# A change to a kernel

A Trainium2 kernel in raw Bass. Each change is traced through the code before it is run; then its result is given, and at the end why.

## The inputs

The reference program's inputs, by name, type and shape:

~~~text
x: float32 [8, 256, 128]
ctx_1024: float32 [8, 256, 128]
L0_attn_W_qkv: float32 [384, 128]
L0_attn_b_qkv: float32 [384]
L0_attn_W_out: float32 [128, 128]
L0_attn_b_out: float32 [128]
L0_xattn_Wq: float32 [128, 128]
L0_xattn_bq: float32 [128]
L0_xattn_Wk: float32 [128, 128]
L0_xattn_bk: float32 [128]
L0_xattn_Wv: float32 [128, 128]
L0_xattn_bv: float32 [128]
L0_ffn_scores: float32 [512, 8]
L0_ffn_expert_weights: float32 [512, 2]
L0_ffn_top_experts: int32 [512, 2]
L0_ffn_w1: float32 [128, 1024]
L0_ffn_w2: float32 [1024, 128]
L1_attn_W_qkv: float32 [384, 128]
L1_attn_b_qkv: float32 [384]
L1_xattn_Wq: float32 [128, 128]
L1_xattn_bq: float32 [128]
L1_xattn_Wk: float32 [128, 128]
L1_xattn_bk: float32 [128]
L1_xattn_Wv: float32 [128, 128]
L1_xattn_bv: float32 [128]
L1_xattn_Wo: float32 [128, 128]
L1_xattn_bo: float32 [128]
L1_ffn_routing_token: float32 [128]
L1_ffn_gamma_l: float32 [128]
L1_ffn_w1_l: float32 [64, 128]
L1_ffn_b1_l: float32 [64]
L1_ffn_w2_l: float32 [128, 64]
L1_ffn_b2_l: float32 [128]
L1_ffn_gamma_h: float32 [128]
L1_ffn_w1_h: float32 [512, 128]
L1_ffn_b1_h: float32 [512]
L1_ffn_w2_h: float32 [128, 512]
L1_ffn_b2_h: float32 [128]
~~~

## The kernel

This version passes the check below. Parts that the changes do not touch are left out, as marked.

~~~python
import concourse.bass as bass
from concourse import mybir
from contextlib import ExitStack
import numpy as np
fp32 = mybir.dt.float32
bf16 = mybir.dt.bfloat16
int32 = mybir.dt.int32
ALU = mybir.AluOpType
ACT = mybir.ActivationFunctionType
AX = mybir.AxisListType
B, S, D = 8, 256, 128
P = 128
NT = S // P
H, DH = 16, 8
HP = H // 2
ROWS = P // 2
MAXROW = ROWS - 2
UW = DH + 1
# ... lines 19 to 23 left out
L = 4
FT = 4
NF = 8
# ... lines 27 to 33 left out
RANKED = 5
# ... lines 35 to 44 stand in the diff
        def sb(name, shape, dt=fp32):
# ... lines 46 to 50 left out
        x_all = sb("x_all", [P, B * NT, D])
        ctxT = sb("ctxT", [P, B * S])
        ident = sb("ident", [P, P])
        ident_bf = sb("ident_bf", [P, P], bf16)
        minus_half = sb("minus_half", [P, FT])
        one_rows = sb("one_rows", [2, S], bf16)
        w_att = sb("w_att", [P, L, 4, D])
        b_qkv = sb("b_qkv", [P, L, 3])
        bv_cols = sb("bv_cols", [P, 2, P])
        b_vo = sb("b_vo", [P, L, 2, D])
# ... lines 61 to 65 left out
        qkf = sb("qkf", [P, 2, 2, S])
        rest = sb("rest", [P, 2, S])
        parts = sb("parts", [P, 2, 2, 3, S], bf16)
        stack = sb("stack", [P, 3, 2, HP, S], bf16)
# ... lines 70 to 72 left out
        negmax = sb("negmax", [P, 2, NT, H], bf16)
        maxrow = sb("maxrow", [DH, 2, 2, S], bf16)
# ... lines 75 to 78 left out
        oT = sb("oT", [P, 2, S])
        k_ctx = sb("k_ctx", [P, B * S])
        v_ctx = sb("v_ctx", [P, B, NT, D])
        v_one = sb("v_one", [P, 2, NT, D])
# ... lines 83 to 85 left out
        probT1 = sb("probT1", [P, 2, NT * S])
# ... lines 87 to 92 left out
        f_xn = sb("f_xn", [P, FT, D])
        f_xnT = sb("f_xnT", [P, FT * P])
        f_hT = probT[:, :, :, :].rearrange("p h t q -> p (h t q)").rearrange("p (f q) -> p f q", f=NF)
        f_w1 = sb("f_w1", [P, NF, P])
        f_w2 = sb("f_w2", [P, NF, D])
        f_ew = sb("f_ew", [P, FT, 2])
        f_wsum = sb("f_wsum", [P, FT])
# ... lines 100 to 144 left out
        s1_ps = [ps(f"s1_ps{i}", [P, NT, S]) for i in range(3)]
        s2_ps = [ps(f"s2_ps{i}", [P, NT, S]) for i in range(2)]
        pv_ps = [ps("pv_ps", [P, 2, S]), s1_ps[2]]
# ... lines 148 to 153 stand in the diff
        kv_psum, kv_copied, v_ctx_ready = sem("kv_psum"), sem("kv_copied"), sem("v_ctx_ready")
# ... lines 155 to 159 left out
        xnT_psum, xnT_ready, qk_psum, qk_ready = sem("xnT_psum"), sem("xnT_ready"), sem("qk_psum"), sem("qk_ready")
        part1_ready, rest_ready, parts_ready = sem("part1_ready"), sem("rest_ready"), sem("parts_ready")
        v_psum, v_ready = sem("v_psum"), sem("v_ready")
        bv_ready, fold_psum, bias_folded = sem("bv_ready"), sem("fold_psum"), sem("bias_folded")
        stacked, first_keys = [sem(f"stacked{i}") for i in range(3)], sem("first_keys")
        s1_psum, max_ready, maxT_psum, maxT_ready = sem("s1_psum"), sem("max_ready"), sem("maxT_psum"), sem("maxT_ready")
# ... lines 166 to 169 left out
        biased, x_ready = sem("biased"), sem("x_ready")
        causal_step = sem("causal_step")
        sc_psum, mask_step, negmax1_ready, bias_ready, prob_ready = (
            sem("sc_psum"), sem("mask_step"), sem("negmax1_ready"), sem("bias_ready"), sem("prob_ready"))
        probT_psum, probT_ready, o1_psum, inv1_ready, x_mid = (
            sem("probT_psum"), sem("probT_ready"), sem("o1_psum"), sem("inv1_ready"), sem("x_mid"))
        f_in, f_stats_ready, f_mv_ready, f_rstd_ready, f_xn_ready = (
            sem("f_in"), sem("f_stats_ready"), sem("f_mv_ready"), sem("f_rstd_ready"), sem("f_xn_ready"))
        f_xnT_psum, f_xnT_ready, f_h_psum, f_h_ready, f_y_psum, f_wsum_ready, f_x = (
            sem("f_xnT_psum"), sem("f_xnT_ready"), sem("f_h_psum"), sem("f_h_ready"), sem("f_y_psum"), sem("f_wsum_ready"), sem("f_x"))
# ... lines 180 to 193 left out
        def wait_stacked(eng, n):
            if n == 0:
                eng.wait_ge(first_keys, STACKED // 2)
# ... lines 197 to 202 stand in the diff
            if lo == B and lo + AHEAD_C <= i + 3 < lo + B:
# ... lines 204 to 229 stand in the diff
        def max_head(h):
# ... lines 231 to 251 stand in the diff
        @block.sync
        def _(sp):
            def load_x(c):
                tiles = slice(4 * c, 4 * c + 4)
# ... lines 256 to 310 left out
        def _(pool):
# ... lines 312 to 325 left out
            def rstd_step_(n):
                u = n % 2
                pool.wait_ge(mv_ready, NT * (n + 1))
                pool.tensor_scalar(rstd[:, u, :], mv[:, u, :, 1], EPS, None, ALU.add).then_inc(rstd_step, 1)
                pool.wait_ge(rstd_step, n + 1)
# ... lines 331 to 337 stand in the diff
                pool.tensor_tensor(x2, x2, b_vo[:, l, 1:2, :].broadcast_to([P, NT, D]), ALU.add).then_inc(biased, 1)
# ... lines 339 to 388 left out
            def f_rstd_step():
                pool.wait_ge(f_mv_ready, FT)
                pool.tensor_scalar(f_rstd[:, :], f_mv[:, :, 1], EPS, None, ALU.add).then_inc(f_rstd_ready, 1)
                pool.wait_ge(f_rstd_ready, 1)
                pool.tensor_tensor(f_rstd[:, :], f_rstd[:, :], minus_half[:, :], ALU.pow).then_inc(f_rstd_ready, 1)
# ... lines 394 to 402 stand in the diff
                        rstd_step_(0)
# ... lines 404 to 431 left out
        def _(act):
            def exps(n, h):
# ... lines 434 to 437 left out
                act.activation(probT[:, c % 8], s2_ps[c % 2][:, :, :], ACT.Exp, scale=DH ** -0.5).then_inc(exp_ready, 1)
            def xnT_copy(n):
# ... lines 440 to 446 stand in the diff
                act.activation(xnT[:, n % 2, :], bank[:, 0, :], ACT.Copy).then_inc(xnT_ready, 1)
# ... lines 448 to 462 stand in the diff
                               bias=b_qkv[:, 1, 1:2]).then_inc(kv_copied, 1)
                act.activation(v_ctx[:, b].rearrange("p t d -> p (t d)"), s2_ps[b % 2][:, 1, :], ACT.Copy).then_inc(kv_copied, 1)
            def max_copy(n, hf):
# ... lines 466 to 472 stand in the diff
                act.dma_start(max_rows(s3, 0)[:, HP // 2 * hf:HP // 2 * (hf + 1), :], maxrow[:, u, hf, :]).then_inc(max_in[s3][hf], 16)
            def u_copy(n):
                act.wait_ge(pv_psum, NG * n + NG)
                if n >= 2:
                    act.wait_ge(u_psum, n - 1)
                act.activation(uT[:, n % 2], pv_ps[0][:, :, :], ACT.Copy).then_inc(uT_ready, 1)
# ... lines 479 to 501 left out
            def oT_copy(n):
                act.wait_ge(oT_psum, n + 1)
                if n >= 2:
# ... lines 505 to 521 stand in the diff
                act.activation(probT1[:, r % 2, 0:w], s2_ps[r % 2][:, :, :].rearrange("p t q -> p (t q)")[:, 0:w],
# ... lines 523 to 529 stand in the diff
                    act.activation(f_hT[:, f, :], s2_ps[f % 2][:, :, :].rearrange("p t q -> p (t q)"),
                                   ACT.Gelu_apprx_tanh).then_inc(f_h_ready, 1)
# ... lines 532 to 535 left out
            load_ctx(0)
# ... lines 537 to 579 stand in the diff
                        for _ in range(KV_AT.get(i, ()).count(h)):
# ... lines 581 to 627 left out
        def _(dve):
            dve.memset(one_rows[:, :], 1.0).then_inc(ones_ready, 1)
            def prepare_v_aug(slots, count):
                dve.memset(v_aug[:, slots].rearrange("p s t h d -> p (s t h d)"), 0.0).then_inc(v_aug_ready, 1)
                dve.wait_ge(v_aug_ready, count + 1)
# ... lines 633 to 649 stand in the diff
                    dve.wait_ge(stats_ready, NT * n + k + 1)
# ... lines 651 to 667 left out
            def fold_bias(e):
# ... lines 669 to 671 left out
                dve.tensor_tensor(b_out, bank, b_out, ALU.add).then_inc(bias_folded, 1)
            def row_max(n, h):
                c = H * n + h
# ... lines 675 to 681 stand in the diff
                dve.wait_ge(u_psum, n + 1)
# ... lines 683 to 690 left out
            def residual(n):
                dve.wait_ge(y_psum, n + 1)
                dve.wait_ge(biased, n + 1)
# ... lines 694 to 715 stand in the diff
                                      negate=True).then_inc(negmax1_ready, 1)
# ... lines 717 to 720 left out
                if r >= 2:
                    dve.wait_ge(prob_ready, NT * (r - 1))
# ... lines 723 to 729 stand in the diff
                dve.wait_ge(o1_psum, r + 1)
                for k in range(NT):
                    i = dve.scalar_tensor_tensor(out=x_all[:, first + k, :], in0=out_ps[:, k * D:(k + 1) * D],
                                                 scalar=den_inv1[:, r % 2, k:k + 1], in1=x_all[:, first + k, :],
# ... lines 734 to 740 stand in the diff
                for k in range(FT):
                    dve.bn_aggr(f_mv[:, k, :], f_stats[:, k, :]).then_inc(f_mv_ready, 1)
            def f_apply():
                dve.wait_ge(f_rstd_ready, 2)
                for k in range(FT):
                    dve.tensor_scalar(f_xn[:, k, :], x_all[:, k, :], f_mv[:, k, 0:1], f_rstd[:, k:k + 1],
                                      ALU.subtract, ALU.mult).then_inc(f_xn_ready, 1)
                dve.wait_ge(f_in, 48)
                dve.tensor_tensor(f_wsum[:, :], f_ew[:, :, 0], f_ew[:, :, 1], ALU.add).then_inc(f_wsum_ready, 1)
# ... lines 750 to 757 stand in the diff
                for k in range(NT):
                    dve.bn_stats(z_stats[:, b % 2, k, :], x_all[:, last_tiles(b).start + k, :]).then_inc(z_stats_ready, 1)
# ... lines 760 to 797 left out
# ... lines 798 to 828 stand in the diff
                    for h in range(H):
                        ln = x if lo else i + 3
                        if h == at(lo, 0, 1) and ln is not None and ln != 1:
                            ln_stats(ln)
                            if ln == 0:
# ... lines 834 to 839 stand in the diff
# ... lines 840 to 945 left out
        def _(pe):
            pe.wait_ge(pool_const, 4)
            def xn_transpose(n):
# ... lines 949 to 951 left out
                for k in range(NT):
# ... lines 953 to 959 stand in the diff
                i = pe.matmul(prep_ps[:, 0, :], w_att[:, l, 0, :], xnT[:, u, :], start=True, stop=True)
# ... lines 961 to 965 left out
            def kv_project(b):
# ... lines 967 to 972 left out
                first = S * b
                pe.matmul(s2_ps[b % 2][:, 0, :], w_att[:, 1, 1, :], ctxT[:, first:first + S], start=True, stop=True)
                for k in range(NT):
                    i = pe.matmul(s2_ps[b % 2][:, 1, k * D:(k + 1) * D], ctxT[:, first + k * P:first + (k + 1) * P], w_att[:, 1, 2, :],
# ... lines 977 to 983 stand in the diff
                    i = pe.matmul(bank[:, 0, k * D:(k + 1) * D], src, w_att[:, l, 2, :], start=True, stop=True)
                i.then_inc(v_psum, 1)
            def fold_matmul(e):
                bank = (out_ps[:, 0:D], prep_ps[:, 0, 0:D])[e]
                pe.wait_ge(bv_ready, 2)
                pe.matmul(bank, bv_cols[:, e, :], w_att[:, (0, 3)[e], 3, :], start=True, stop=True).then_inc(fold_psum, 1)
# ... lines 990 to 996 stand in the diff
                rows = slice(ROWS * (h % 2), ROWS * (h % 2) + MAXROW + 1)
                i = pe.matmul(s2_ps[c % 2][:, k, :], stack[rows, s3, 1, h // 2, k * P:(k + 1) * P], stack[rows, s3, 0, h // 2, :],
# ... lines 999 to 1001 left out
            def scores_for_max(n, h, k):
# ... lines 1003 to 1009 stand in the diff
            def both_scores(n, h, second, first):
                c, d = H * n + h, H * (n + 1) + h
# ... lines 1012 to 1042 left out
            def u_transpose(n):
# ... lines 1044 to 1049 stand in the diff
                        i = pe.transpose(out_ps[:, c:c + P], uT[:, n % 2, hf, k * P:(k + 1) * P], ident[:, :])
# ... lines 1051 to 1056 left out
            def xr_transpose(b):
                pe.wait_ge(xr_ready, b + 1)
                for k in range(NT):
                    i = pe.transpose(prep_ps[:, 0, k * P:(k + 1) * P], xr[:, b % 2, k, :], ident[:, :])
                i.then_inc(xrT_psum, 1)
# ... lines 1062 to 1068 stand in the diff
                pe.wait_ge(s_tok_ready, b + 1)
                if b == 0:
                    pe.wait_ge(max_ready, 2 * H * B)
# ... lines 1072 to 1081 left out
            def up(q, chunks=range(NC)):
                for f in chunks:
                    c = NC * q + f
                    if c >= 2:
# ... lines 1086 to 1106 stand in the diff
                bank = s2_ps[r % 2][:, :, :].rearrange("p t q -> p (t q)")
                for q, k, c in prob_tiles(n):
# ... lines 1109 to 1223 stand in the diff
                            prep_free = (maxT_ready, 2 * i + 2)
# ... lines 1225 to 1244 left out
                        if h == 10 and has(i + 1, lo):
                            if prep_free:
                                pe.wait_ge(*prep_free)
                            max_transpose(i + 1, 0)
                            prep_free = (maxT_ready, 2 * (i + 1) + 1)
# ... lines 1250 to 1256 stand in the diff
                            prep_free = (v_ready, v_count(x))
# ... lines 1258 to 1369 left out
~~~

## The check

Each version is built for the chip and then run in the instruction-level simulator with its race detector on. The run must end, and the outputs must be finite and agree with the reference within bounds. A version can fail by a data race, a semaphore race, a deadlock, NaN or inf, wrong values, a read of memory that it has not written, or a refusal by the build. The simulator fills memory that was never written with NaN and refuses most reads of bytes that still belong to an earlier tile. The race detector takes semaphore waits and drains, with what follows from them, as order. Queue order serves between TensorE's matmuls and transposes, except in the row-tile case below; on another engine it does not order a compute instruction's write after an earlier compute instruction's read, whatever the distance. It also counts as data races, when nothing orders them, two engines on one PSUM bank and 32-partition quadrant, reads included; two matmuls from different row tiles of one tiling mode into one bank and quadrant; and two Pool instructions in which different Q7 cores both read or both write the same 16 partitions, the cores being counted from each operand's start partition. A wait on an engine's compute instruction covers its earlier compute instructions. Most reads of SBUF or PSUM bytes last written under another tensor's name are refused, padding included.

## Change 1, to the kernel above

~~~diff
--- before.py
+++ after.py
@@ -35,10 +35,20 @@
 TOP = 80.0
 LN2 = float(np.log(2.0))
 KV_AT = {-2: (15, 15, 15), -1: (1, 4, 7, 10, 13)}
-FIRST = (0, 1, B)
+FIRST = (0, 1, B, B + 1, B + 2)
 AHEAD = 2
 AHEAD_C = 3
 SELF = (0, 2)
+CROSS, CAUSAL, LAST = 1, 2, 3
+MIDDLE = ((CROSS, 2), (CROSS, 0), (CROSS, 1), (CROSS, 3), (CROSS, 4), (CAUSAL, 2), (CROSS, 5), (CROSS, 6), (CROSS, 7), (CAUSAL, 3),
+          (LAST, 2), (CAUSAL, 4), (CAUSAL, 5), (CAUSAL, 6), (LAST, 3), (CAUSAL, 7), (LAST, 4), (CAUSAL, 0), (CAUSAL, 1))
+WORK = tuple((0, b) for b in range(B)) + MIDDLE + tuple((LAST, b) for b in (5, 6, 7, 0, 1))
+MID_END = B + len(MIDDLE)
+IS_MID = tuple(l in (CROSS, CAUSAL) for l, b in WORK)
+LAST_AT = tuple(n for n in range(len(WORK)) if WORK[n][0] == LAST)
+FFN_STEP = B + 11
+PEEK = {FFN_STEP: 8, FFN_STEP + 1: 2, FFN_STEP + 2: 2, FFN_STEP + 3: 2, FFN_STEP + 4: 2}
+PEEKED = FFN_STEP + 5
 def build(nc, t):
     ctx = ExitStack()
     with ctx:
@@ -148,6 +158,7 @@
         prep_ps = ps("prep_ps", [P, 2, S])
         out_ps = ps("out_ps", [P, 512])
         prep_bf = prep_ps[:, :, :].bitcast(bf16)
+        peek_bf = s1_ps[2][:, :, :].bitcast(bf16)
         x_in = [sem(f"x_in{i}") for i in range(4)]
         w_in, w_cross_in, w_rest_in, b_rest_in = sem("w_in"), sem("w_cross_in"), sem("w_rest_in"), sem("b_rest_in")
         ctx_in = [sem(f"ctx_in{i}") for i in range(2)]
@@ -197,6 +208,14 @@
             eng.wait_ge(stacked[n % 3], STACKED * (n // 3 + 1) - (STACKED // 2 if n % 3 == 0 else 0))
         def has(n, lo):
             return lo <= n < lo + B
+        def layer(n):
+            return WORK[n][0]
+        def batch(n):
+            return WORK[n][1]
+        def place_of(l, b):
+            return WORK.index((l, b))
+        def mid(n):
+            return sum(IS_MID[:n])
         def prepared(i, lo):
             if lo == 0 and i + 3 < B + AHEAD:
                 return i + 3
@@ -204,26 +223,28 @@
                 return item(i + 3)
             return None
         def v_count(n):
-            return n + 1 if n < B else max(B, n + 1 - B)
+            return sum(l != CROSS for l, b in WORK[:n + 1])
         def in_middle(n):
-            return B + AHEAD <= n < 3 * B + AHEAD_C
+            return B + AHEAD <= n < MID_END
         def ahead(i, d):
-            return [n for n in (i + d, i + d + 1) if n - i == d + (n >= 3 * B) and in_middle(n)]
-        FFN_STEP = B + 5
+            return [i + d] if in_middle(i + d) else []
         def at(lo, first, second):
             return second if lo else first
         def steps_of(lo):
-            return range(-3, B) if lo == 0 else range(B - 1, 2 * B)
+            return range(-3, B) if lo == 0 else range(B, 2 * B)
         def item(m):
-            return m if m < B else m + 2 * B
-        def batch(n):
-            return n % B if n < 2 * B else (n + FT // NT) % B
+            return m if m < B else LAST_AT[m - B]
         def tiles(n):
             return slice(NT * batch(n), NT * batch(n) + NT)
         def last_tiles(b):
-            return tiles(3 * B + b)
+            return tiles(LAST_AT[b])
         def many(n):
-            return n if n < B else n - 2 * B
+            return n if n < B else B + LAST_AT.index(n)
+        def first_bank(c):
+            return s1_ps[2] if H * B <= c < H * (B + 1) else s1_ps[c % 3]
+        def peeks(i):
+            first = sum(count for step, count in PEEK.items() if step < i)
+            return range(first, first + PEEK.get(i, 0))
         out_ps2 = out_ps[:, :].rearrange("p (t q) -> p t q", q=S)
         def max_column(h):
             return h // 8 * 8 + h % 2 * 4 + h // 2 % 4
@@ -231,21 +252,27 @@
             return h ^ 1
         def up_bank(c):
             return (s1_ps if c < NC else s2_ps)[c % 2][:, :, :].rearrange("p t q -> p (t q)")
+        def max_bank(n, hf):
+            return (peek_bf if n == B else prep_bf)[0:DH, hf if n == B else 0, :]
+        def experts_down(i):
+            return range(2 * (i - FFN_STEP) - 2, 2 * (i - FFN_STEP)) if 0 < i - FFN_STEP <= FT // 2 else range(0)
+        def expert_bank(k):
+            return out_ps[:, S + D * (k % 2):S + D * (k % 2 + 1)]
         def heavy_bank(b):
             return s1_ps[b % 2][:, 0, :].rearrange("p (t d) -> p t d", d=D)
         def light_bank(b):
             return (prep_ps, out_ps2)[b % 2][:, 0, :].rearrange("p (t d) -> p t d", d=D)
         def split(eng, m):
-            n, u = m, m % 2
+            n, u, w = m, m % 2, item(m) % 2
             eng.wait_ge(qk_ready, 2 * item(m) + 2)
             if m >= 1:
                 eng.wait_ge(parts_ready, m)
             if m >= 2:
                 wait_stacked(eng, m - 2)
-            eng.tensor_copy(parts[:, u, :, 0, :], qkf[:, u]).then_inc(part1_ready, 1)
+            eng.tensor_copy(parts[:, u, :, 0, :], qkf[:, w]).then_inc(part1_ready, 1)
             eng.wait_ge(part1_ready, n + 1)
-            eng.tensor_tensor(rest[:, :, :], qkf[:, u], parts[:, u, :, 0, :], ALU.subtract).then_inc(rest_ready, 1)
-            eng.tensor_tensor(parts[:, u, :, 1, :], qkf[:, u], parts[:, u, :, 0, :], ALU.subtract).then_inc(rest_ready, 1)
+            eng.tensor_tensor(rest[:, :, :], qkf[:, w], parts[:, u, :, 0, :], ALU.subtract).then_inc(rest_ready, 1)
+            eng.tensor_tensor(parts[:, u, :, 1, :], qkf[:, w], parts[:, u, :, 0, :], ALU.subtract).then_inc(rest_ready, 1)
             eng.wait_ge(rest_ready, 2 * n + 2)
             eng.tensor_tensor(parts[:, u, :, 2, :], rest[:, :, :], parts[:, u, :, 1, :], ALU.subtract).then_inc(parts_ready, 1)
             eng.wait_ge(parts_ready, n + 1)
@@ -331,7 +358,7 @@
                 pool.tensor_tensor(rstd[:, u, :], rstd[:, u, :], minus_half[:, 0:NT], ALU.pow).then_inc(rstd_ready, 1)
             def add_bias(m):
                 n = item(m)
-                l = n // B
+                l = layer(n)
                 pool.wait_ge(bias_folded, 1 if l == 0 else 2)
                 pool.wait_ge(xn_ready, n + 1)
                 x2 = x_all[:, tiles(n), :]
@@ -394,9 +421,9 @@
             for lo in MANY:
                 if lo == B:
                     mask_of_ranks()
-                    for n in range(B, 3 * B + AHEAD_C):
+                    for n in range(B, MID_END):
                         rstd_step_(n)
-                        if n == B + 6:
+                        if n == FFN_STEP:
                             f_rstd_step()
                 for n in range(lo, lo + B):
                     if n == 0:
@@ -440,7 +467,7 @@
                 bank = pv_ps[0] if in_middle(n) else prep_ps
                 act.wait_ge(xnT_psum, n + 1)
                 if n >= 2:
-                    if (n - 2) // B == 1:
+                    if layer(n - 2) == CROSS:
                         act.wait_ge(qk_psum, n - 1)
                     else:
                         act.wait_ge(v_psum, v_count(n - 2))
@@ -448,15 +475,15 @@
             def qk_copy(n):
                 act.wait_ge(qk_psum, n + 1)
                 if n >= 2:
-                    if B <= n - 2 < 3 * B:
-                        act.wait_ge(sc_psum, n - 2 - B + 1)
+                    if IS_MID[n - 2]:
+                        act.wait_ge(sc_psum, mid(n - 2) + 1)
                     else:
                         act.wait_ge(parts_ready, many(n - 2) + 1)
                 if n == 0:
                     act.wait_ge(w_in, 48)
-                for a in range(1 if n // B == 1 else 2):
+                for a in range(1 if layer(n) == CROSS else 2):
                     act.activation(qkf[:, n % 2, a, :], prep_ps[:, a, :], ACT.Identity,
-                                   bias=b_qkv[:, n // B, a:a + 1]).then_inc(qk_ready, 2 if n // B == 1 else 1)
+                                   bias=b_qkv[:, layer(n), a:a + 1]).then_inc(qk_ready, 2 if layer(n) == CROSS else 1)
             def kv_copy(b):
                 act.wait_ge(kv_psum, b + 1)
                 act.activation(k_ctx[:, S * b:S * b + S], s2_ps[b % 2][:, 0, :], ACT.Identity,
@@ -466,7 +493,7 @@
                 act.wait_ge(maxT_psum, 2 * n + hf + 1)
                 if n >= 2:
                     act.wait_ge(max_in[(n - 2) % 3][hf], 16 * ((n - 2) // 3 + 1))
-                act.activation(maxrow[:, n % 2, hf, :], prep_bf[0:DH, 0, 0:S], ACT.Copy).then_inc(maxT_ready, 1)
+                act.activation(maxrow[:, n % 2, hf, :], max_bank(n, hf)[:, 0:S], ACT.Copy).then_inc(maxT_ready, 1)
             def place_max(n, hf):
                 u, s3 = n % 2, n % 3
                 act.wait_ge(maxT_ready, 2 * n + hf + 1)
@@ -505,17 +532,17 @@
                     act.wait_ge(y_psum, n - 1)
                 act.activation(oT[:, n % 2, :], out_ps[:, 0:S], ACT.Copy).then_inc(oT_ready, 1)
             def softmax_exps(n):
-                r = n - B
+                r = mid(n)
                 act.wait_ge(bias_ready, r + 1)
                 if r >= 2:
                     act.wait_ge(probT_psum, r - 1)
                 for k in range(NT):
-                    w = P if n >= 2 * B and k == 0 else S
+                    w = P if layer(n) == CAUSAL and k == 0 else S
                     act.activation(prob[:, r % 2, k, 0:w], s1_ps[r % 2][:, k, 0:w], ACT.Exp, bias=negbias[:, r % 2, k:k + 1],
                                    scale=D ** -0.5, accum_out=den[:, r % 2, k:k + 1]).then_inc(prob_ready, 1)
             def probT_copy(n):
-                r = n - B
-                w = 3 * P if n >= 2 * B else 4 * P
+                r = mid(n)
+                w = 3 * P if layer(n) == CAUSAL else 4 * P
                 act.wait_ge(probT_psum, r + 1)
                 if r >= 2:
                     act.wait_ge(o1_psum, r - 1)
@@ -523,7 +550,7 @@
                                ACT.Copy).then_inc(probT_ready, 1)
             def f_xnT_copy():
                 act.wait_ge(f_xnT_psum, 1)
-                act.activation(f_xnT[:, :], prep_ps[:, :, :].rearrange("p t q -> p (t q)"), ACT.Copy).then_inc(f_xnT_ready, 1)
+                act.activation(f_xnT[:, :], pv_ps[1][:, :, :].rearrange("p t q -> p (t q)"), ACT.Copy).then_inc(f_xnT_ready, 1)
             def expert_gelus(first, end):
                 for f in range(first, end):
                     act.wait_ge(f_h_psum, f + 1)
@@ -537,43 +564,41 @@
             load_ctx(1)
             for lo in MANY:
                 if lo == B:
-                    for i in range(B, 3 * B + 1):
-                        expert = i == FFN_STEP
-                        if expert:
+                    for i in range(B, MID_END):
+                        if i > B and IS_MID[i - 1]:
                             probT_copy(i - 1)
+                        if i == B:
+                            u_copy(B - 1)
+                        if i == FFN_STEP:
+                            f_xnT_copy()
+                        for n in ahead(i, 1):
+                            qk_copy(n)
+                        if IS_MID[i]:
                             softmax_exps(i)
-                            f_xnT_copy()
-                            expert_gelus(0, 4)
-                            for n in ahead(i, 1):
-                                qk_copy(n)
-                            expert_gelus(4, 6)
-                            for n in ahead(i, 2):
-                                xnT_copy(n)
-                            expert_gelus(6, NF)
-                        else:
-                            if B <= i - 1 < 3 * B:
-                                probT_copy(i - 1)
-                            if i == B:
-                                u_copy(B - 1)
-                            for n in ahead(i, 1):
-                                qk_copy(n)
-                            if i < 3 * B:
-                                softmax_exps(i)
-                            for n in ahead(i, 2):
-                                xnT_copy(n)
-                            if i == B:
-                                oT_copy(B - 1)
+                        for n in ahead(i, 2):
+                            xnT_copy(n)
+                        if i == B:
+                            oT_copy(B - 1)
+                        if i == FFN_STEP:
+                            expert_gelus(0, NF)
+                        if i == PEEKED:
+                            act.wait_ge(maxT_psum, 2 * B + 2)
+                            for hf in range(2):
+                                max_copy(B, hf)
+                                place_max(B, hf)
                 kv_done = 0 if lo == 0 else B
                 for i in steps_of(lo):
                     x = prepared(i, lo)
                     for h in range(H):
                         if has(i, lo):
                             exps(i, h)
+                        if (i, h) == (B, 0):
+                            probT_copy(MID_END - 1)
                         if h == 1 and has(i - 1, lo):
                             u_copy(i - 1)
-                        if h == 3 and has(i, lo):
+                        if h == 3 and has(i, lo) and i != B:
                             max_copy(i, 1)
-                        if h == 4 and has(i, lo):
+                        if h == 4 and has(i, lo) and i != B:
                             place_max(i, 1)
                         if h == 3 and x is not None:
                             xnT_copy(x)
@@ -633,17 +658,17 @@
                 dve.memset(v_aug[:, slots, :, :, DH:DH + 1].rearrange("p s t h d -> p (s t h) d"), 1.0).then_inc(v_aug_ready, 1)
             prepare_v_aug(slice(0, 2), 0)
             def ln_stats(n):
-                u, l = n % 2, n // B
+                u, l = n % 2, layer(n)
                 if l == 0 and n % 2 == 0:
                     dve.wait_ge(x_in[n // 2], 16)
-                if l == 1:
-                    dve.wait_ge(x_ready, n - B + 1)
-                if l == 2:
-                    dve.wait_ge(x_mid, batch(n) + 1)
+                if l == CROSS:
+                    dve.wait_ge(x_ready, batch(n) + 1)
+                if l == CAUSAL:
+                    dve.wait_ge(x_mid, mid(place_of(CROSS, batch(n))) + 1)
                     if batch(n) < FT // NT:
                         dve.wait_ge(f_x, FT)
-                if l == 3:
-                    dve.wait_ge(x_mid, n - 2 * B + 1)
+                if l == LAST:
+                    dve.wait_ge(x_mid, mid(place_of(CAUSAL, batch(n))) + 1)
                 for k in range(NT):
                     dve.bn_stats(stats[:, u, k, :], x_all[:, tiles(n).start + k, :]).then_inc(stats_ready, 1)
                 for k in range(NT):
@@ -675,7 +700,7 @@
                 dve.wait_ge(s1_psum, c + 1)
                 if h == 0 and n >= 2:
                     dve.wait_ge(maxT_psum, 2 * (n - 1))
-                dve.tensor_reduce(negmax[:, n % 2, :, max_column(max_head(h))], s1_ps[c % 3][:, :, :], axis=AX.X, op=ALU.max,
+                dve.tensor_reduce(negmax[:, n % 2, :, max_column(max_head(h))], first_bank(c)[:, :, :], axis=AX.X, op=ALU.max,
                                   negate=True).then_inc(max_ready, 1)
             def normalise(n):
                 u = n % 2
@@ -694,22 +719,22 @@
                 x2 = x_all[:, tiles(item(n)), :]
                 dve.tensor_tensor(x2, out_ps[:, 0:S].rearrange("p (t d) -> p t d", d=D), x2, ALU.add).then_inc(x_ready, 1)
             def v_copy_one(n):
-                r = n - B
+                r = mid(n)
                 dve.wait_ge(v_psum, v_count(n))
                 if r >= 2:
                     dve.wait_ge(o1_psum, r - 1)
                 bank = pv_ps[1] if in_middle(n) else prep_ps
                 dve.tensor_tensor(v_one[:, r % 2], bank[:, 0, :].rearrange("p (t d) -> p t d", d=D),
-                                  b_vo[:, n // B, 0:1, :].broadcast_to([P, NT, D]), ALU.add).then_inc(v_ready, 1)
+                                  b_vo[:, layer(n), 0:1, :].broadcast_to([P, NT, D]), ALU.add).then_inc(v_ready, 1)
             def softmax_bias(n):
-                r = n - B
+                r = mid(n)
                 sc = s1_ps[r % 2]
                 dve.wait_ge(sc_psum, r + 1)
-                if n >= 2 * B:
+                if layer(n) == CAUSAL:
                     for k in range(NT):
                         dve.tensor_tensor(sc[:, k, k * P:(k + 1) * P], sc[:, k, k * P:(k + 1) * P], causal[:, :],
                                           ALU.add).then_inc(mask_step, 1)
-                    dve.wait_ge(mask_step, NT * (n - 2 * B + 1))
+                    dve.wait_ge(mask_step, NT * sum(l == CAUSAL for l, b in WORK[:n + 1]))
                     dve.tensor_reduce(negbias_raw[:, r % 2, 0:1], sc[:, 0, 0:P], axis=AX.X, op=ALU.max,
                                       negate=True).then_inc(negmax1_ready, 1)
                     dve.tensor_reduce(negbias_raw[:, r % 2, 1:2], sc[:, 1, :], axis=AX.X, op=ALU.max,
@@ -723,7 +748,7 @@
                 dve.tensor_scalar(negbias[:, r % 2, :], negbias_raw[:, r % 2, :], D ** -0.5, None,
                                   ALU.mult).then_inc(bias_ready, 1)
             def residual_one(n):
-                r, first = n - B, tiles(n).start
+                r, first = mid(n), tiles(n).start
                 dve.wait_ge(prob_ready, NT * (r + 1))
                 dve.reciprocal(den_inv1[:, r % 2, :], den[:, r % 2, :]).then_inc(inv1_ready, 1)
                 dve.wait_ge(inv1_ready, r + 1)
@@ -734,7 +759,7 @@
                                                  op0=ALU.mult, op1=ALU.add)
                 i.then_inc(x_mid, 1)
             def f_norm_stats():
-                dve.wait_ge(x_mid, FT // NT)
+                dve.wait_ge(x_mid, max(mid(place_of(CROSS, b)) for b in range(FT // NT)) + 1)
                 for k in range(FT):
                     dve.bn_stats(f_stats[:, k, :], x_all[:, k, :]).then_inc(f_stats_ready, 1)
                 dve.wait_ge(f_stats_ready, FT)
@@ -750,8 +775,8 @@
             def f_residual(k):
                 if k == 0:
                     dve.wait_ge(f_wsum_ready, 1)
-                dve.wait_ge(f_y_psum, k + 1)
-                dve.scalar_tensor_tensor(out=x_all[:, k, :], in0=out_ps[:, S:S + D], scalar=f_wsum[:, k:k + 1],
+                dve.wait_ge(f_y_psum, k // 2 * 2 + 2)
+                dve.scalar_tensor_tensor(out=x_all[:, k, :], in0=expert_bank(k), scalar=f_wsum[:, k:k + 1],
                                          in1=x_all[:, k, :], op0=ALU.mult, op1=ALU.add).then_inc(f_x, 1)
             def z_norm_stats(b):
                 dve.wait_ge(x_ready, B + b + 1)
@@ -798,31 +823,40 @@
             for lo in MANY:
                 if lo == B:
                     fold_gamma()
-                    for i in range(B, 3 * B + 1):
+                    for i in range(B, MID_END):
                         if i == B:
                             normalise(B - 1)
-                        if B <= i < 3 * B:
+                        if IS_MID[i]:
                             softmax_bias(i)
+                        if i != FFN_STEP:
+                            for h in peeks(i)[:1]:
+                                row_max(B, h)
                         for n in ahead(i, 3):
                             ln_stats(n)
-                        if B <= i - 1 < 3 * B:
+                        for k in experts_down(i):
+                            f_residual(k)
+                        if i > B and IS_MID[i - 1]:
                             residual_one(i - 1)
-                        if 0 < i - FFN_STEP <= FT:
-                            f_residual(i - FFN_STEP - 1)
                         for n in ahead(i, 1):
-                            if 2 * B <= n < 3 * B:
+                            if layer(n) == CAUSAL:
                                 v_copy_one(n)
-                            elif n >= 3 * B:
+                            elif layer(n) == LAST:
                                 if many(n) in FIRST:
                                     split(dve, many(n))
                                 v_copy_ahead(many(n))
                         for n in ahead(i, 3):
                             ln_apply(n)
+                        if i == FFN_STEP:
+                            for h in peeks(i):
+                                row_max(B, h)
+                        else:
+                            for h in peeks(i)[1:]:
+                                row_max(B, h)
                         if i == B:
                             residual(B - 1)
-                        if i == B + 3:
+                        if i == FFN_STEP - 3:
                             f_norm_stats()
-                        if i == B + 4:
+                        if i == FFN_STEP - 2:
                             f_apply()
                 for i in steps_of(lo):
                     x = prepared(i, lo)
@@ -834,6 +868,8 @@
                                 ln_stats(1)
                         if has(i + 1, lo):
                             row_max(i + 1, h)
+                        if (i, h) == (B, 0):
+                            residual_one(MID_END - 1)
                         if h == 2 and ln is not None and ln != 1:
                             ln_apply(ln)
                             if ln == 0:
@@ -953,7 +989,7 @@
                     i = pe.transpose(bank[:, 0, k * P:(k + 1) * P], xn[:, u, k, :], ident[:, :])
                 i.then_inc(xnT_psum, 1)
             def qk_project(n):
-                u, l = n % 2, n // B
+                u, l = n % 2, layer(n)
                 pe.wait_ge(xnT_ready, n + 1)
                 if n == 0:
                     pe.wait_ge(w_in, 48)
@@ -977,7 +1013,7 @@
                                   start=True, stop=True)
                 i.then_inc(kv_psum, 1)
             def v_project(n):
-                u, l = n % 2, n // B
+                u, l = n % 2, layer(n)
                 bank = pv_ps[1] if in_middle(n) else prep_ps
                 for k in range(NT):
                     src = xnT[:, u, k * P:(k + 1) * P] if l in SELF else ctxT[:, S * batch(n) + k * P:S * batch(n) + (k + 1) * P]
@@ -990,7 +1026,7 @@
             def max_transpose(n, hf):
                 pe.wait_ge(max_ready, H * n + 8 * hf + 8)
                 for k in range(NT):
-                    i = pe.transpose(prep_bf[0:DH, 0, k * P:(k + 1) * P], negmax[:, n % 2, k, 8 * hf:8 * hf + 8], ident_bf[:, :])
+                    i = pe.transpose(max_bank(n, hf)[:, k * P:(k + 1) * P], negmax[:, n % 2, k, 8 * hf:8 * hf + 8], ident_bf[:, :])
                 i.then_inc(maxT_psum, 1)
             def scores(n, h, k):
                 c, s3 = H * n + h, n % 3
@@ -1003,7 +1039,7 @@
                 c, s3 = H * n + h, n % 3
                 p, hp = max_head(h) % 2, h // 2
                 rows = slice(ROWS * p, ROWS * p + MAXROW)
-                i = pe.matmul(s1_ps[c % 3][:, k, :], stack[rows, s3, 0, hp, k * P:(k + 1) * P], stack[rows, s3, 1, hp, :],
+                i = pe.matmul(first_bank(c)[:, k, :], stack[rows, s3, 0, hp, k * P:(k + 1) * P], stack[rows, s3, 1, hp, :],
                               start=True, stop=True)
                 if k == NT - 1:
                     i.then_inc(s1_psum, 1)
@@ -1044,6 +1080,8 @@
                 pe.wait_ge(uT_ready, n + 1)
                 if n >= 1:
                     pe.wait_ge(x_ready, n)
+                if n == B:
+                    pe.wait_ge(x_mid, 2 * B)
                 for k in range(NT):
                     for hf in range(2):
                         c = (2 * k + hf) * P
@@ -1062,7 +1100,7 @@
             def out_project(n):
                 pe.wait_ge(oT_ready, n + 1)
                 for k in range(NT):
-                    i = pe.matmul(out_ps[:, k * D:(k + 1) * D], oT[:, n % 2, k * P:(k + 1) * P], w_att[:, item(n) // B, 3, :],
+                    i = pe.matmul(out_ps[:, k * D:(k + 1) * D], oT[:, n % 2, k * P:(k + 1) * P], w_att[:, layer(item(n)), 3, :],
                                   start=True, stop=True)
                 i.then_inc(y_psum, 1)
             def spread_scores(b):
@@ -1086,21 +1124,29 @@
                         pe.wait_ge(d_h_ready, c - 1)
                     pe.matmul(up_bank(c), d_w1[:, f, :], xrT[:, 2 * S * q:2 * S * (q + 1)],
                               start=True, stop=True).then_inc(d_h_psum, 1)
+            def peek_scores(h):
+                c = H * B + h
+                if h == 0:
+                    wait_stacked(pe, B)
+                if h >= 1:
+                    pe.wait_ge(max_ready, c)
+                for k in range(NT):
+                    scores_for_max(B, h, k)
             def scores_one(n):
-                r, u = n - B, n % 2
+                r, u = mid(n), n % 2
                 pe.wait_ge(qk_ready, 2 * n + 2)
                 if r >= 2:
                     pe.wait_ge(prob_ready, NT * (r - 1))
                 for k in range(NT):
-                    w = P if n >= 2 * B and k == 0 else S
-                    keys = k_ctx[:, S * batch(n):S * batch(n) + S] if n < 2 * B else qkf[:, u, 1, 0:w]
+                    w = P if layer(n) == CAUSAL and k == 0 else S
+                    keys = k_ctx[:, S * batch(n):S * batch(n) + S] if layer(n) == CROSS else qkf[:, u, 1, 0:w]
                     i = pe.matmul(s1_ps[r % 2][:, k, 0:w], qkf[:, u, 0, k * P:(k + 1) * P], keys, start=True, stop=True)
                 i.then_inc(sc_psum, 1)
             def prob_tiles(n):
-                tiles = [(0, 0), (1, 0), (1, 1)] if n >= 2 * B else [(0, 0), (1, 0), (1, 1), (0, 1)]
+                tiles = [(0, 0), (1, 0), (1, 1)] if layer(n) == CAUSAL else [(0, 0), (1, 0), (1, 1), (0, 1)]
                 return [(q, k, c * P) for c, (q, k) in enumerate(tiles)]
             def prob_transpose(n):
-                r = n - B
+                r = mid(n)
                 pe.wait_ge(prob_ready, NT * (r + 1))
                 if r >= 2:
                     pe.wait_ge(probT_ready, r - 1)
@@ -1109,115 +1155,134 @@
                     i = pe.transpose(bank[:, c:c + P], prob[:, r % 2, q, k * P:(k + 1) * P], ident[:, :])
                 i.then_inc(probT_psum, 1)
             def weighted_sum_one(n):
-                r = n - B
+                r = mid(n)
                 pe.wait_ge(probT_ready, r + 1)
-                if n < 2 * B:
-                    pe.wait_ge(v_ctx_ready, r + 1)
+                if layer(n) == CROSS:
+                    pe.wait_ge(v_ctx_ready, batch(n) + 1)
                 else:
                     pe.wait_ge(v_ready, v_count(n))
                 if r >= 1:
                     pe.wait_ge(x_mid, r)
-                if FFN_STEP < n <= FFN_STEP + FT:
-                    pe.wait_ge(f_x, n - FFN_STEP)
+                for k in experts_down(n + 1)[1:]:
+                    pe.wait_ge(f_x, k + 1)
                 for q in range(NT):
                     tiles = sorted((k, c) for q2, k, c in prob_tiles(n) if q2 == q)
                     for k, c in tiles:
-                        i = pe.matmul(out_ps[:, q * D:(q + 1) * D], probT1[:, r % 2, c:c + P], v_ctx[:, batch(n), k, :] if n < 2 * B else v_one[:, r % 2, k, :],
+                        i = pe.matmul(out_ps[:, q * D:(q + 1) * D], probT1[:, r % 2, c:c + P], v_ctx[:, batch(n), k, :] if layer(n) == CROSS else v_one[:, r % 2, k, :],
                                       start=(k == 0), stop=(k == tiles[-1][0]))
                 i.then_inc(o1_psum, 1)
             def expert_transpose():
                 pe.wait_ge(f_xn_ready, FT)
-                pe.wait_ge(qk_ready, 2 * (FFN_STEP + 1))
+                pe.wait_ge(v_ready, v_count(FFN_STEP))
                 for k in range(FT):
-                    i = pe.transpose(prep_ps[:, k // 2, (k % 2) * P:(k % 2 + 1) * P], f_xn[:, k, :], ident[:, :])
+                    i = pe.transpose(pv_ps[1][:, k // 2, (k % 2) * P:(k % 2 + 1) * P], f_xn[:, k, :], ident[:, :])
                 i.then_inc(f_xnT_psum, 1)
-                pe.wait_ge(f_xnT_ready, 1)
+            def expert_ready():
                 pe.wait_ge(f_in, 48)
-                pe.wait_ge(probT_ready, FFN_STEP - B)
+                pe.wait_ge(probT_ready, mid(FFN_STEP))
             def expert_up(f):
                 if f >= 2:
                     pe.wait_ge(f_h_ready, f - 1)
                 pe.matmul(s2_ps[f % 2][:, :, :].rearrange("p t q -> p (t q)"), f_w1[:, f, :], f_xnT[:, :],
                           start=True, stop=True).then_inc(f_h_psum, 1)
-            def expert_down(k, n):
-                pe.wait_ge(x_mid, n - B)
-                if k >= 1:
-                    pe.wait_ge(f_x, k)
+            def expert_down(k, done):
+                if k % 2 == 0:
+                    pe.wait_ge(x_mid, done)
+                if k >= 2:
+                    pe.wait_ge(f_x, k - 1)
                 for f in range(NF):
-                    i = pe.matmul(out_ps[:, S:S + D], f_hT[:, f, k * P:(k + 1) * P], f_w2[:, f, :],
+                    i = pe.matmul(expert_bank(k), f_hT[:, f, k * P:(k + 1) * P], f_w2[:, f, :],
                                   start=(f == 0), stop=(f == NF - 1))
-                i.then_inc(f_y_psum, 1)
+                if k % 2:
+                    i.then_inc(f_y_psum, 2)
             for lo in MANY:
                 if lo == B:
-                    for i in range(B, 3 * B + 1):
+                    for i in range(B, MID_END):
                         if i == B:
                             weighted_sum(B - 1, 3)
                             pe.wait_ge(max_ready, H * B)
-                        expert = i == FFN_STEP
                         if i == B + 1:
                             pe.wait_ge(x_ready, B)
-                        if B <= i < 3 * B:
+                        if IS_MID[i]:
                             scores_one(i)
-                        if expert:
+                        if i == FFN_STEP:
                             expert_transpose()
-                            expert_up(0)
-                            expert_up(1)
                         if i == B:
                             u_transpose(B - 1)
-                        if expert:
-                            expert_up(2)
-                            expert_up(3)
                         for n in ahead(i, 1):
                             pe.wait_ge(qk_ready, 2 * n)
                             qk_project(n)
-                        if expert:
-                            expert_up(4)
-                            expert_up(5)
+                        if i != FFN_STEP:
+                            for h in peeks(i)[:1]:
+                                pe.wait_ge(v_ready, v_count(i))
+                                peek_scores(h)
                         for n in ahead(i, 2):
                             pe.wait_ge(xnT_ready, n)
                             xn_transpose(n)
                         if i == B:
                             pe.wait_ge(exp_ready, H * B)
-                        if expert:
-                            expert_up(6)
-                            expert_up(7)
-                        if 0 < i - FFN_STEP <= FT:
-                            expert_down(i - FFN_STEP - 1, i - 1)
-                        if B <= i - 1 < 3 * B:
+                        for k in experts_down(i):
+                            expert_down(k, mid(i - 1))
+                        if i == FFN_STEP:
+                            pe.wait_ge(f_xnT_ready, 1)
+                        if i == PEEKED:
+                            pe.wait_ge(v_ready, v_count(i))
+                            pe.wait_ge(max_ready, H * (B + 1))
+                            for hf in range(2):
+                                max_transpose(B, hf)
+                        if i > B and IS_MID[i - 1]:
                             weighted_sum_one(i - 1)
                         for n in ahead(i, 1):
-                            if n >= 2 * B:
+                            if layer(n) != CROSS:
                                 pe.wait_ge(v_ready, v_count(n - 1))
+                                if i != FFN_STEP and len(peeks(i)):
+                                    pe.wait_ge(max_ready, H * B + peeks(i)[0] + 1)
+                                if i == PEEKED:
+                                    pe.wait_ge(maxT_ready, 2 * B + 2)
                                 v_project(n)
-                        if expert:
+                        if i == FFN_STEP:
+                            expert_ready()
+                            for f in range(NF):
+                                expert_up(f)
+                                if f == 1:
+                                    pe.wait_ge(v_ready, v_count(i + 1))
+                                if f >= 1:
+                                    peek_scores(f - 1)
+                            peek_scores(NF - 1)
                             pe.wait_ge(f_h_ready, NF)
-                        if B <= i < 3 * B:
+                        else:
+                            for h in peeks(i)[1:]:
+                                for n in ahead(i, 1):
+                                    pe.wait_ge(v_ready, v_count(n))
+                                peek_scores(h)
+                        if IS_MID[i] and i != MID_END - 1:
                             prob_transpose(i)
                         if i == B:
                             o_transpose(B - 1)
                             out_project(B - 1)
-                    pe.wait_ge(prob_ready, NT * 2 * B)
-                    pe.wait_ge(v_ready, v_count(3 * B + AHEAD_C - 1))
-                prep_free = (qk_ready, 2 * (3 * B + AHEAD_C)) if lo else None
+                prep_free = (qk_ready, 2 * MID_END) if lo else None
                 kv_done = 0 if lo == 0 else B
                 for i in steps_of(lo):
                     x = prepared(i, lo)
                     if i == B:
-                        pe.wait_ge(probT_ready, 2 * B)
-                        pe.wait_ge(xnT_ready, 3 * B + AHEAD_C)
-                        pe.wait_ge(v_ready, v_count(3 * B + AHEAD_C - 1))
-                        pe.wait_ge(x_mid, 2 * B)
+                        pe.wait_ge(probT_ready, 2 * B - 1)
+                        pe.wait_ge(prob_ready, NT * (2 * B - 1))
+                        pe.wait_ge(xnT_ready, MID_END)
+                        pe.wait_ge(v_ready, v_count(MID_END - 1))
                     if x == B:
                         pe.wait_ge(w_rest_in, 16)
                     for h in range(H):
                         if (i, h) == (0, 0):
                             pe.wait_ge(kv_copied, 2 * B)
                         both_scores(i, h, has(i, lo), has(i + 1, lo))
+                        if (i, h) == (B, 0):
+                            prob_transpose(MID_END - 1)
+                            weighted_sum_one(MID_END - 1)
                         if i == 2 * B - 1 and h % 3 == 2:
                             spread_scores(h // 3)
                         if h == 1 and has(i - 1, lo):
                             weighted_sum(i - 1, 3)
-                        if h == 3 and has(i, lo):
+                        if h == 3 and has(i, lo) and i != B:
                             if prep_free:
                                 pe.wait_ge(*prep_free)
                             max_transpose(i, 1)
@@ -1250,7 +1315,7 @@
                         for _ in range(KV_AT.get(i, ()).count(h)):
                             kv_project(kv_done)
                             kv_done += 1
-                        if h == 14 and x is not None and x // B != 1:
+                        if h == 14 and x is not None and layer(x) != CROSS:
                             if prep_free:
                                 pe.wait_ge(*prep_free)
                             v_project(x)
~~~

### Trace

1. The hunks in order.
- Constants: FIRST widened to B+2, a WORK table, PEEK, FFN_STEP = 19, PEEKED = 24.
- `peek_bf` is a bf16 view of s1_ps[2]. Helpers `layer`, `batch`, `mid`, `v_count`, `item`, `many`, `first_bank`, `max_bank` and `experts_down` are new or rewritten; `split` reads qkf by the parity of item(m).
- Pool: rstd loop to MID_END, f_rstd after n = 19.
- ACT: qk_copy, xnT_copy, softmax_exps, the max copy from `max_bank`, f_xnT from pv_ps[1], a new middle loop.
- DVE: x_mid waits, row_max through `first_bank`, the expert residual in pairs, peeked row_max.
- PE: peek scores in s1_ps[2], experts, the last prob transpose moved to (8, 0), prologue step i = 7 gone.

2. Table. n = 8..26 is C2 C0 C1 C3 C4 A2 C5 C6 C7 A3 L2 A4 A5 A6 L3 A7 L4 A0 A1 (C cross, A causal, L last); 27..31 is L5 L6 L7 L0 L1. MID_END = 27 and LAST_AT = (18,22,24,27,28,29,30,31). The middle holds 16 softmax items: mid(18) = mid(19) = 10, mid(23) = 13, mid(25) = 14, mid(26) = 15. `ahead(i, d)` serves 10..26 once each for d = 1 and 2, and 11..26 for d = 3. The first phase prepares 8 and 9, and DVE's `ln = x if lo else i + 3` makes item 10's statistics at i = 7.

3. Do layer inputs exist when normalised? ln_stats(13) at i = 10 wants x_mid 1, from residual_one(8) at i = 9. n = 18 at i = 15 wants 6, from residual_one(13) at 14. n = 22 at i = 19 wants 10, from residual_one(17) at 18. n = 24 at i = 21 wants 11, from residual_one(19) at 20. n = 25 at i = 22 also wants f_x 4; `experts_down` gives (0,1) at 20 and (2,3) at 21. n = 31 wants x_mid 16, made at (8,0), before i = 12. n = 8 wants x_ready 3 at i = 5. No wait looks forward.

4. qkf slots. `qk_copy` writes n % 2. Items 18, 22, 24 all have parity 0, while m = 8, 9, 10 alternate. Could split(9) read the wrong slot? `w = item(m) % 2` gives 0 for 22. Reuse: qk_copy(20) follows n-2 = 18, not mid, so it waits parts_ready many(18)+1 = 9. qk_copy(24) waits parts_ready 10. qk_copy(22) follows causal 20 and waits sc_psum 12. Each is the last reader of its slot.

5. Step 19 on all engines. PE: scores_one(19), then expert_transpose waits v_ready v_count(19) = 12, met by DVE at i = 18, so pv_ps[1] (which is s1_ps[2]) has been read. Then qk_project(20), xn_transpose(21), `wait_ge(f_xnT_ready, 1)`, v_project(20). ACT: f_xnT_copy, qk_copy(20), softmax_exps(19), xnT_copy(21), gelus. DVE: softmax_bias(19), ln_stats(22), v_copy_one(20) with o1_psum 10 (ten sums done by i = 18), ln_apply(22), row_max(8, 0..7). expert_up(0) and (1) run, then v_ready v_count(20), then peek_scores(0). In these orders no cycle appears.

6. Two row tiles in one bank? `max_head(h) % 2` alternates rows 0 and 64 and all peeks share s1_ps[2]. The Trainium skill's PSUM page says different row tiles may not access one bank together. Here `if h >= 1: pe.wait_ge(max_ready, c)`: peek 1 waits 129, the row_max of head 0, itself behind s1_psum 129, which rides the previous peek's k = 1 matmul. The tiles never overlap.

7. Peeks against v_project in s1_ps[2]. i = 20: peek 8 after v_ready v_count(20); v_project(21) waits max_ready 128+8+1 = 137; peek 9 waits v_ready v_count(21). DVE's v_copy_one(21) needs o1_psum 11, issued by weighted_sum_one(19) before v_project(21). i = 23: peeks 14, 15; v_project(24) waits 143. i = 24: PE waits v_ready v_count(24) and max_ready 144, transposes both halves, and v_project(25) waits maxT_ready 18. ACT first waits maxT_psum 18, so it never reads beside PE's second transpose. The bf16 view gives 512 columns per half, 256 used; even pairs land aligned.

8. Experts share out_ps with the weighted sums. expert_down(0) waits x_mid 10, so DVE has left the bank. f_y_psum rises by 2 only after k = 1, and f_residual(0) waits 2, so DVE does not read while k = 1 writes. weighted_sum_one(19) waits f_x 2. expert_down(2) waits x_mid 11; weighted_sum_one(20) waits f_x 4. Groups are closed one after another, so the bank-wide flag clear of each start loses no partial sum. s2_ps for expert_up is free by probT_ready 10, and prob_transpose(19) follows f_h_ready 8.

9. Skipped softmax steps 18, 22, 24: PE, ACT and DVE all test IS_MID[i] and IS_MID[i-1], so weighted_sum, probT_copy and residual_one stay paired. v_copy_one(26), r = 15, waits o1_psum 14, from step 24. The mask_step wait counts causal items times 2, matching two increments each.

10. Joint at i = 8 of the last phase. PE waits probT_ready 15, prob_ready 30, xnT_ready 27, v_ready v_count(26). both_scores(8,0): s2_ps[0] had r = 14, copied; d = 144 falls outside `first_bank`'s special range and takes s1_ps[0], whose r = 14 exps are done. prob_transpose(26) goes to s2_ps[1] after prob_ready 32, which also frees s1_ps[1] for d = 145. ACT runs exps(8,0) then probT_copy(26); DVE runs row_max(9,0) then residual_one(26). s1_ps[2] for d = 146 was freed by v_count(26). u_transpose(8) waits x_mid 16 before out_ps. prep_ps waits qk_ready 54.

11. Maxima of item 8: PE, ACT and DVE drop the h = 3 work for i = B, and the i = 7 prologue is replaced by peeks and PEEKED. Increment totals remain 16 for s1_psum and max_ready, and 2 for maxT. max_copy(8) waits max_in[0] at 48, made by item 6.

12. f_hT aliases probT. exps(8,0) waits on scores issued after every expert_down, so those reads are over. SP's stack DMAs for m = 9 and 10, the rest of Pool's split loop and both_scores' waits are left out; the printed lines show no conflict with them.

13. Forecast: the riskiest access is the sharing of s1_ps[2] by peeks, values, expert transpose and max transpose. Between peeks and values it is closed by `pe.wait_ge(max_ready, H * B + peeks(i)[0] + 1)` with the v_ready waits. No fault is found in the printed lines; the residual risk lies in unseen ones.

Verdict before the run: it passes the check (chance of passing: 82 in 100).

### Result

The version passed the check. It also gave the right result on a Trainium2 chip.

## Why change 1 passed

A near version failed with a data race:

~~~text
PsumBankConflict: PSUM bank conflict (core 0): Activation READ(s1_ps2) and the earlier PE WRITE(s1_ps2) both use PSUM bank 2, partitions 0-31, and nothing orders them: the earlier instruction is PE instruction #1227 and engine Activation is only synchronized with PE instructions through #1225.
Prior Instruction I-5896 :  PE Matmult out=[dt.bfloat16@s1_ps2_set+640:[[1024, 8], [1, 128]]] in=[dt.bfloat16@ident_bf_sb_set:[[128, 128], [1, 128]], dt.bfloat16@negmax_sb_set+24:[[64, 128], [1, 8]]] start_tensor_calc=True stop_tensor_calc=True is_transpose=True tile_size=(128, 32) tile_position=(0, 0)  update:S[maxT_psum]++1
[cut]
~~~

From that version to this one:

~~~diff
--- before.py
+++ after.py
@@ -264,5 +264,5 @@
             return (prep_ps, out_ps2)[b % 2][:, 0, :].rearrange("p (t d) -> p t d", d=D)
         def split(eng, m):
-            n, u = m, m % 2
+            n, u, w = m, m % 2, item(m) % 2
             eng.wait_ge(qk_ready, 2 * item(m) + 2)
             if m >= 1:
@@ -270,8 +270,8 @@
             if m >= 2:
                 wait_stacked(eng, m - 2)
-            eng.tensor_copy(parts[:, u, :, 0, :], qkf[:, u]).then_inc(part1_ready, 1)
+            eng.tensor_copy(parts[:, u, :, 0, :], qkf[:, w]).then_inc(part1_ready, 1)
             eng.wait_ge(part1_ready, n + 1)
-            eng.tensor_tensor(rest[:, :, :], qkf[:, u], parts[:, u, :, 0, :], ALU.subtract).then_inc(rest_ready, 1)
-            eng.tensor_tensor(parts[:, u, :, 1, :], qkf[:, u], parts[:, u, :, 0, :], ALU.subtract).then_inc(rest_ready, 1)
+            eng.tensor_tensor(rest[:, :, :], qkf[:, w], parts[:, u, :, 0, :], ALU.subtract).then_inc(rest_ready, 1)
+            eng.tensor_tensor(parts[:, u, :, 1, :], qkf[:, w], parts[:, u, :, 0, :], ALU.subtract).then_inc(rest_ready, 1)
             eng.wait_ge(rest_ready, 2 * n + 2)
             eng.tensor_tensor(parts[:, u, :, 2, :], rest[:, :, :], parts[:, u, :, 1, :], ALU.subtract).then_inc(parts_ready, 1)
@@ -583,4 +583,5 @@
                             expert_gelus(0, NF)
                         if i == PEEKED:
+                            act.wait_ge(maxT_psum, 2 * B + 2)
                             for hf in range(2):
                                 max_copy(B, hf)
~~~

The change moves the maxima of item 8 into `peek_bf`, a view of `s1_ps[2]`. Both halves, `max_bank(n, hf)`, now lie in one 2 KiB bank, and PE issues both `max_transpose` calls back to back at `PEEKED`. `max_copy(8, 0)` waits `maxT_psum` only to 17, which the last transpose of half 0 gives. PE may then still be writing half 1 into the same bank and partitions.

The passing version puts `act.wait_ge(maxT_psum, 2 * B + 2)`, that is 18, before the first copy.

The near version lacked that line. Its message shows the pair: an Activation READ of `s1_ps2` against the PE transpose at +640 (512 for half 1, 128 for k = 1), `negmax` +24. Activation was synchronized only through #1225; the writer was #1227, which carries the increment to 18.

The deciding rule, from the message and the Trainium skill's PSUM page, is that two engines on one bank and quadrant need an order even where the columns are disjoint.

In the other direction, `pe.wait_ge(maxT_ready, 2 * B + 2)` holds `v_project(25)` behind both copies.

The other differing lines make `split` read `qkf[:, w]`. For m = 9 the item is 22, in slot 0, where `u` is 1. The message does not concern this, and its effect alone was not run.

The trace in hindsight. Step 7 decided it: it names `maxT_psum` 18 as what keeps ACT's read off the second transpose, which is the near version's race. Step 4 rightly closed the `qkf` slot with `w`.

Step 11 is partly false: "PE, ACT and DVE drop the h = 3 work for i = B". Only PE and ACT carry `i != B` there; DVE's maxima of item 8 move because step i = 7 is no longer in `steps_of(B)`.

The other recounted values hold: `mid(19)` 10, `v_count(19)` 12, waits 129, 137 and 143, `max_in[0]` 48, `qk_ready` 54.

Step 12 rested on left-out lines (stack DMAs, Pool's split loop, `both_scores`); the pass settles those doubts for the checker, and the correct chip result agrees.

To carry over. When two results that used to be produced apart are placed in one PSUM bank and quadrant and issued back to back, check that the reader of the first waits for the last write of the two, not only for its own half, or that the second write waits for that read.
